# A change to a kernel

A Trainium2 kernel in raw Bass. Each change is traced through the code before it is run; then its result is given, and at the end why.

## The inputs

From the reference program:

~~~python
kernel_name = 'mk_dlrm_tower_d1_rec_r8_524a89'
~~~

The reference program's inputs, by name, type and shape:

~~~text
dense_ctx: float32 [512, 16]
ids: int32 [512, 39]
tbl_0: float32 [1250, 16]
tbl_1: float32 [1250, 16]
tbl_2: float32 [125000, 16]
tbl_3: float32 [1250, 16]
tbl_4: float32 [1250, 16]
tbl_5: float32 [125000, 16]
tbl_6: float32 [125000, 16]
tbl_7: float32 [12500, 16]
tbl_8: float32 [125000, 16]
tbl_9: float32 [1000, 16]
tbl_10: float32 [1000, 16]
tbl_11: float32 [125000, 16]
tbl_12: float32 [1000, 16]
tbl_13: float32 [1250, 16]
tbl_14: float32 [1000, 16]
tbl_15: float32 [12500, 16]
tbl_16: float32 [1250, 16]
tbl_17: float32 [125000, 16]
tbl_18: float32 [1000, 16]
tbl_19: float32 [12500, 16]
tbl_20: float32 [12500, 16]
tbl_21: float32 [12500, 16]
tbl_22: float32 [1000, 16]
tbl_23: float32 [12500, 16]
tbl_24: float32 [12500, 16]
tbl_25: float32 [1000, 16]
tbl_26: float32 [12500, 16]
tbl_27: float32 [1000, 16]
tbl_28: float32 [125000, 16]
tbl_29: float32 [1000, 16]
tbl_30: float32 [1000, 16]
tbl_31: float32 [1250, 16]
tbl_32: float32 [1000, 16]
tbl_33: float32 [1250, 16]
tbl_34: float32 [12500, 16]
tbl_35: float32 [1250, 16]
tbl_36: float32 [1250, 16]
tbl_37: float32 [1000, 16]
tbl_38: float32 [12500, 16]
W_top1: float32 [400, 512]
b_top1: float32 [512]
W_top2: float32 [512, 256]
b_top2: float32 [256]
W_top3: float32 [256, 1]
L0_rec_w0: float32 [1521, 128]
L0_rec_w1: float32 [4992, 128]
L0_rec_w2: float32 [4992, 128]
L0_rec_b0: float32 [128]
L0_rec_b1: float32 [128]
L0_rec_b2: float32 [128]
~~~

## The kernel

This version passes the check below. Parts that the changes do not touch are left out, as marked.

~~~python
import concourse.bass as bass
import numpy as np
from concourse import mybir
from contextlib import ExitStack
FIELDS = 39
EMB = 16
BATCH = 512
UNITS = 128
TOP1, TOP2 = 512, 256
CB = 32
CHUNKS = BATCH // CB
ROWS = CB * EMB
COLS = 128
TILES = ROWS // COLS
GATHERS = 10
SLOT_FIELDS = 128 // CB
LAST_SLOTS = FIELDS * CB - (GATHERS - 1) * 128
OFFSETS = (FIELDS + 1) // 2
PER_TILE = 128 // FIELDS
PAIR_OFFSETS = list(range(2, OFFSETS))
PAIR_TILES = len(PAIR_OFFSETS) // PER_TILE
PAIR_ROWS = PER_TILE * FIELDS
EXTRA = 128 - PAIR_ROWS
EXTRA_PAIRS = [(0, 0, 1, FIELDS - 1), (2, 2 * EXTRA, 2 * EXTRA + 1, 2 * EXTRA - 1)]
SQUARES = PAIR_TILES
PAIR_GROUPS = [[0, 1], [2, 3], [4, 5], [6]]
NP = len(PAIR_GROUPS)
PICKED = 3
SCRATCH_FIELDS = FIELDS + 5 * SLOT_FIELDS
DMA_SCRATCH = 4096
PER_BANK = 4
A_BANKS = 5
BANKS = -(-FIELDS // PER_BANK)
D_BANKS = BANKS - A_BANKS
A_FIELDS = A_BANKS * PER_BANK - 1
D_FIELDS = FIELDS - A_FIELDS
ADDS = A_BANKS - 1
LEFT = (D_FIELDS - 3, D_FIELDS - 2)
TOTAL = (D_FIELDS - 4) % PER_BANK
MERGES = 3
A_RING, D_RING = 2, 3
SUMS = 5
LEAD = 7
PATTERN = ["D", "A"] * 5
JOBS = []
for _it in range(CHUNKS + 1):
    JOBS += [(1, _it, _q) for _q in range(TILES)] if _it < CHUNKS else []
    JOBS += [(2, _it - 1, _q) for _q in range(TILES)] if _it else []
NJ = len(JOBS)
JOB_AT = {j: n for n, j in enumerate(JOBS)}
def step_at(it, q):
    return JOB_AT[(1, it, q) if q < TILES else (2, it - 1, q - TILES)]
FINISHES = [(0, 0, None, None), (0, 1, (0, 3), (0, 16)), (1, 0, (step_at(1, 0), 3), (step_at(1, 1), 0))]
for _it in range(1, CHUNKS + 1):
    if _it >= 2:
        _q = 0 if _it < CHUNKS else TILES
        FINISHES.append((2, _it - 2, (step_at(_it, _q), 3), (step_at(_it, _q + 1), 3)))
    if _it < CHUNKS - 1:
        FINISHES.append((0, _it + 1, (step_at(_it, 3), 0), (step_at(_it, 3), 14)))
    if _it < CHUNKS:
        FINISHES.append((1, _it, (step_at(_it, 4), 3), (step_at(_it, 5), 3 if _it < CHUNKS - 1 else 1)))
FINISHES.append((2, CHUNKS - 1, None, None))
FINISH_NO = {(k, c): f for f, (k, c, _, _) in enumerate(FINISHES)}
NORMS = [([(0, 0)], None, None, None), ([(0, 1)], (1, 1), (1, 0), (1, 4)),
         ([(1, 0)], (step_at(1, 1), 3), (step_at(1, 1), 1), (step_at(1, 1), 9))]
for _it in range(1, CHUNKS + 1):
    if _it < CHUNKS - 1:
        NORMS.append(([(0, _it + 1)], (step_at(_it, 4), 1), (step_at(_it, 4), 0), (step_at(_it, 4), 6)))
    _items = [(1, _it)] if _it < CHUNKS else []
    _items += [(2, _it - 2)] if _it >= 2 else []
    if _it == CHUNKS - 1:
        NORMS.append((_items, (step_at(_it, 5), 4), (step_at(_it, 5), 1), (step_at(_it, 5), 9)))
    else:
        NORMS.append((_items, (step_at(_it, 5), 7), (step_at(_it, 5), 3), (step_at(_it, 6), 2)))
NORMS.append(([(2, CHUNKS - 1)], None, None, None))
HALVES_AT = {}
for _b, (_items, _, _, _at) in enumerate(NORMS):
    for _k, _c in _items:
        if _at and _k < 2:
            if _c == (1 if _k == 0 else 0):
                HALVES_AT[_k + 1, _c] = (1, 3) if _k == 0 else (step_at(1, 1), 4)
            else:
                HALVES_AT[_k + 1, _c] = (step_at(_c - 1, 5), 0) if _k == 0 else \
                    (step_at(_c, 6), 1) if _c < CHUNKS - 1 else (step_at(_c, 5), 3)
NORM_NO = {item: b for b, (items, _, _, _) in enumerate(NORMS) for item in items}
PAIRS_AT, SQUARES_AT, PAIR_MATMULS_AT = {}, {}, {}
for _c in range(1, CHUNKS):
    _it = _c - 1
    if _it == 0:
        _made = []
        _summed = {(0, 0): [0, 1], (0, 2): [2, 3], (0, 4): [4, 5], (0, 6): [6]}
    else:
        _first = (step_at(_it, 0), 2) if _it == 1 else (step_at(_it - 1, 7), 12)
        _made = [_first, (step_at(_it, 0), 12), (step_at(_it, 1), 12 if _it > 1 else 17), (step_at(_it, 2), 5)]
        _summed = {(step_at(_it, 0), 5): [0], (step_at(_it, 0), 8): [1], (step_at(_it, 1), 1): [2],
                   (step_at(_it, 1), 4): [3], (step_at(_it, 2), 1): [4], (step_at(_it, 2), 4): [5],
                   (step_at(_it, 2), 8): [6]}
    if _it:
        SQUARES_AT[step_at(_it, 1), 3] = _c
    PAIRS_AT.update({at: (_c, p) for p, at in enumerate(_made)})
    PAIR_MATMULS_AT.update({at: (_c, tiles) for at, tiles in _summed.items()})
TURNS_AT = {((0, 4) if _c == 1 else (step_at(_c - 1, 3), 2)): _c for _c in range(1, CHUNKS)}
TURN_COPIES_AT = {((0, 2) if _c == 1 else (step_at(_c - 1, 3), 1)): _c for _c in range(1, CHUNKS)}
W_LOADS = {1: [(0, 16), (16, 28), (28, 39)], 2: [(0, 14), (14, 27), (27, 39)]}
W_PIECES = {1: [(0, 16), (16, 28), (28, 39)], 2: [(0, 7), (7, 14), (14, 21), (21, 27), (27, 33), (33, 39)]}
GATHERS_BEFORE = 7
# ... lines 107 to 109 left out
CTX_ROWS = 2 * 32 + EMB
CTX_STEP = step_at(5, 0)
TOP_AT = {(NJ - 1, 2): 0, (NJ - 1, 4): 1, (NJ - 1, 6): 2}
FEATURE_AT = [0, BATCH, 2 * BATCH + CB]
def cin_kernel(nc, idx_in, base_in, table, ctx_t, w0a, w0b, w1, w2, b0, b1, b2,
               w_top1, b_top1, w_top2, b_top2, w_top3, out):
    f32, f32r, i32 = mybir.dt.float32, mybir.dt.float32r, mybir.dt.int32
    ALU, ACT, AX = mybir.AluOpType, mybir.ActivationFunctionType, mybir.AxisListType
    F32_MAX = float(np.finfo(np.float32).max)
    scratch = nc.dram_tensor("x_scratch", [CHUNKS, SCRATCH_FIELDS * CB, EMB], f32, kind="Internal").ap()
    with ExitStack() as ctx:
        def sb(name, shape, dt=f32):
            return ctx.enter_context(nc.sbuf_tensor(name, shape, dt))
        def pb(name):
            return ctx.enter_context(nc.psum_tensor(name, [128, 512], f32))
        def sem(name):
            return ctx.enter_context(nc.semaphore(name))
        ids_sb = sb("ids_sb", [128, CHUNKS * GATHERS], i32)
        base_sb = sb("base_sb", [128, GATHERS], i32)
        idx = sb("idx", [128, 2, GATHERS], i32)
        gathered = sb("gathered", [128, 2, GATHERS, EMB])
        x_pairs = sb("x_pairs", [128, PAIR_TILES + 2, ROWS])
        x_rot = x_pairs[:, 0:PAIR_TILES, :]
        x_reps = [x_pairs[:, PAIR_TILES + i, :] for i in range(2)]
        x_rep = x_reps[0]
        z0 = sb("z0", [128, PAIR_TILES + 1, ROWS])
        w0_sb = sb("w0_sb", [128, PAIR_TILES + 1, UNITS])
        z0s = sb("z0s", [PAIR_ROWS, ROWS], f32r)
        w0s = sb("w0s", [PAIR_ROWS, UNITS], f32r)
        low_rows = sb("low_rows", [128, 2])
        ones = sb("ones", [128, 128])
        identity = sb("identity", [128, 128])
        w_raw = {k: sb(f"w{k}_raw", [128, FIELDS, UNITS]) for k in (1, 2)}
        w_hi = {k: sb(f"w{k}_hi", [128, FIELDS, UNITS], f32r) for k in (1, 2)}
        w_lo = {k: sb(f"w{k}_lo", [128, FIELDS, UNITS], f32r) for k in (1, 2)}
        t = sb("t", [128, 3, ROWS])
        squares = sb("squares", [128, ROWS])
        dsum = sb("dsum", [128, 3, CB])
        ssq = sb("ssq", [128, 3, CB])
        root = sb("root", [128, 3, CB])
        r_first = sb("r_first", [128, 3, CB])
        h = sb("h", [128, FEATURE_AT[2] + BATCH])
        prev = sb("prev", [128, 2, ROWS])
        prev_hi = {k: sb(f"prev{k}_hi", [128, 2, ROWS], f32r) for k in (1, 2)}
        prev_lo = {k: sb(f"prev{k}_lo", [128, 2, ROWS], f32r) for k in (1, 2)}
        x_col = sb("x_col", [128, 3, TILES, FIELDS + 1])
        sums = sb("sums", [128, SUMS, PER_BANK, UNITS])
        scaled = sb("scaled", [128, A_BANKS - 1, PER_BANK, UNITS])
        twice = scaled[0:FIELDS, 0, 0, 0:2 * FIELDS]
        turns = scaled[0:FIELDS, 1, 0:PICKED, :]
        w0b_sb = scaled[:, 2:4, :, :].rearrange("p a i u -> p (a i) u")[:, 0:PAIR_TILES, :]
        bias = sb("bias", [128, 3])
        top1c_sb = sb("top1c_sb", [CTX_ROWS, TOP1], f32r)
# ... lines 163 to 191 left out
        w_hi_made = {k: sem(f"w{k}_hi_made") for k in (1, 2)}
        w_lo_made = {k: sem(f"w{k}_lo_made") for k in (1, 2)}
        ones_made = sem("ones_made")
        identity_made = sem("identity_made")
# ... lines 196 to 198 left out
        x_squared = sem("x_squared")
        squares_hi_made = sem("squares_hi_made")
        twice_made = sem("twice_made")
        turns_made = sem("turns_made")
        picked = sem("picked")
        pairs_made = sem("pairs_made")
        pairs_summed = sem("pairs_summed")
        x_turn_done = sem("x_turn_done")
        x_col_made = sem("x_col_made")
        a_ready = sem("a_ready")
        a_scaled = sem("a_scaled")
        a_added = sem("a_added")
        d_ready = sem("d_ready")
        d_added = sem("d_added")
        merged = sem("merged")
        turn_done = sem("turn_done")
        biased = sem("biased")
        squared = sem("squared")
        values_summed = sem("values_summed")
        squares_summed = sem("squares_summed")
        norm_done = sem("norm_done")
        root_done = sem("root_done")
        root_tried = sem("root_tried")
        prev_first_made = sem("prev_first_made")
        prev_first_hi_made = sem("prev_first_hi_made")
# ... lines 224 to 234 left out
        top_bias_loaded = sem("top_bias_loaded")
        h1_ps = sem("h1_ps")
        h1_done = sem("h1_done")
        h2_ps = sem("h2_ps")
        h2_done = sem("h2_done")
        y_ps = sem("y_ps")
        y_done = sem("y_done")
        y_stored = sem("y_stored")
        PAIR_LOADS = [2 * PER_TILE + 3, 2 * PER_TILE + 3, PER_TILE, 0]
        NOT_LOADED = [PER_TILE + 2, 1, 0, 0]
        R_STEPS = 4
        TOP_LOADS = 2 * 3 + 2
        def a_fields_of(a):
            return min(PER_BANK, A_FIELDS - a * PER_BANK)
        def d_fields_of(d):
            return min(PER_BANK, D_FIELDS - d * PER_BANK)
        def d_count(n, d):
            return n * D_FIELDS + min(PER_BANK * (d + 1), D_FIELDS)
        def gathered_by(c):
            return 16 * GATHERS * (c // 2 + 1)
        def x_of(c, q, m):
            return x_col[:, c % 3, q, m:m + 1]
        def load_rows(queue, c, p, to, first, dims):
            rows = scratch[c, :, :].rearrange("(m b) e -> m (b e)", b=CB)
            at = rows[first:first + 1, :]
            queue.dma_start(to, bass.AP(at.tensor, at.offset, dims + [[1, ROWS]])).then_inc(pairs_loaded[p], 16)
        def load_reps(queue, c, p):
            for kk in range(PER_TILE):
                load_rows(queue, c, p, x_reps[p][kk * FIELDS:(kk + 1) * FIELDS, :], 0, [[ROWS, FIELDS]])
            load_rows(queue, c, p, x_reps[p][PAIR_ROWS:128, :], EXTRA_PAIRS[p][1], [[2 * ROWS, EXTRA]])
        def load_partners(queue, c, p):
            tiles = [i for i in PAIR_GROUPS[p] if c or i >= PICKED]
            if tiles:
                for kk in range(PER_TILE):
                    load_rows(queue, c, p, x_rot[kk * FIELDS:(kk + 1) * FIELDS, tiles[0]:tiles[0] + len(tiles), :],
                              PAIR_OFFSETS[PER_TILE * tiles[0] + kk], [[ROWS, FIELDS], [PER_TILE * ROWS, len(tiles)]])
            if p < 2:
                tile, _, *partners = EXTRA_PAIRS[p]
                for i, partner in enumerate(partners):
                    if tile + i in tiles:
                        load_rows(queue, c, p, x_rot[PAIR_ROWS:128, tile + i, :], partner, [[2 * ROWS, EXTRA]])
        def pairs_landed(c, p):
            return 16 * ((c + 1) * PAIR_LOADS[p] - NOT_LOADED[p])
        raws = {1: w1, 2: w2}
        def load_raw(queue, k, part):
            lo, hi = W_LOADS[k][part]
            queue.dma_start(w_raw[k][:, lo:hi, :], raws[k][:, lo:hi, :]).then_inc(w_loaded[k][part], 16)
        def bdim(ap):
            return ap.rearrange("p (b e) -> p b e", e=EMB)
        def feature_columns(items):
            k, c = items[0]
            first = h[:, FEATURE_AT[k] + c * CB:FEATURE_AT[k] + (c + 1) * CB]
            ats = [FEATURE_AT[k] + c * CB for k, c in items]
            steps = {b - a for a, b in zip(ats, ats[1:])} or {CB}
            assert len(steps) == 1
            return bass.AP(first.tensor, first.offset, [first.ap[0], [steps.pop(), len(items)], [1, CB]])
        block = ctx.enter_context(nc.Block())
        @block.gpsimd
        def _(pool):
            def make_rows(c):
                nc.gpsimd.tensor_tensor(out=idx[:, c % 2, :], in0=ids_sb[:, c * GATHERS:(c + 1) * GATHERS],
                                        in1=base_sb[:, :], op=ALU.add).then_inc(idx_made, 1)
            def start_chunk(c):
                if c >= 2:
                    pool.wait_ge(scratch_stored, (c - 1) * 48)
                pool.wait_ge(idx_made, c + 1)
            def gather(c, j):
                n = 128 if j < GATHERS - 1 else LAST_SLOTS
                nc.gpsimd.indirect_dma_start(
                    out=gathered[0:n, c % 2, j, :], out_offset=None, in_=table[:, :],
                    in_offset=bass.IndirectOffsetOnAxis(ap=idx[0:n, c % 2, j:j + 1], axis=0)
                ).then_inc(gather_done[c % 2], 16)
                if j == GATHERS // 2 and 1 <= c < CHUNKS - 1:
                    pool.wait_ge(gather_done[(c - 1) % 2], gathered_by(c - 1))
                    make_rows(c + 1)
            def add_bank(at):
                n, a = divmod(at, A_BANKS)
                if n >= NJ or a == 0:
                    return
                pool.wait_ge(a_scaled, at + 1)
                if a > 1:
                    pool.wait_ge(a_added, ADDS * n + a - 1)
                w = a_fields_of(a)
                nc.gpsimd.tensor_tensor(out=sums[:, n % SUMS, 0:w, :], in0=sums[:, n % SUMS, 0:w, :],
                                        in1=scaled[:, a - 1, 0:w, :], op=ALU.add).then_inc(a_added, 1)
            def low(k, c):
                pool.wait_ge(prev_hi_made[k], c + 1)
                nc.gpsimd.tensor_tensor(out=prev_lo[k][:, c % 2, :], in0=prev[:, k - 1, :],
                                        in1=prev_hi[k][:, c % 2, :].bitcast(f32),
                                        op=ALU.subtract).then_inc(prev_lo_made[k], 1)
            nc.gpsimd.memset(ones[:, :], 1.0).then_inc(ones_made, 1)
            pool.wait_ge(ones_made, 1)
            nc.gpsimd.affine_select(out=identity[:, :], in_=ones[:, :], pattern=[[-1, 128]], base=0,
                                    channel_multiplier=1, compare_op=ALU.is_equal,
                                    fill=0.0).then_inc(identity_made, 1)
            nc.gpsimd.memset(low_rows[:, :], -1.0).then_inc(low_rows_set, 1)
            for step, (col, base, sign) in enumerate(((0, -2 * FIELDS, 1), (1, -FIELDS, 1), (1, 2 * FIELDS - 1, -1))):
                pool.wait_ge(low_rows_set, step + 1)
                nc.gpsimd.affine_select(out=low_rows[:, col:col + 1], in_=low_rows[:, col:col + 1], pattern=[[0, 1]],
                                        base=base, channel_multiplier=sign, compare_op=ALU.is_ge,
                                        fill=0.0).then_inc(low_rows_set, 1)
            pool.wait_ge(ids_loaded, 32)
            make_rows(0)
            make_rows(1)
            start_chunk(0)
            for j in range(GATHERS):
                gather(0, j)
            start_chunk(1)
            for j in range(GATHERS):
                gather(1, j)
            start_chunk(2)
            for j in range(GATHERS_BEFORE):
                gather(2, j)
            for at in range(LEAD):
                add_bank(at)
            for n in range(NJ):
                k, c, q = JOBS[n]
                it, place = (c, q) if k == 1 else (c + 1, q + TILES)
                per_step = 3 if it == 0 else 2
                first = place * per_step if it + 2 < CHUNKS else GATHERS
                if it == 0:
                    first += GATHERS_BEFORE
                elif it + 2 < CHUNKS and place == 0:
                    start_chunk(it + 2)
                for a in range(A_BANKS):
                    add_bank(A_BANKS * n + LEAD + a)
                    if 1 <= a <= per_step and first + a - 1 < GATHERS:
                        gather(it + 2, first + a - 1)
                    for item, at in HALVES_AT.items():
                        if at == (n, a):
                            low(*item)
        @block.sync
        def _(sp):
            def store_chunk(c):
                g = gathered[:, c % 2, :, :]
                dst = scratch[c, :, :]
                full = (GATHERS - 1) * 128
                sp.wait_ge(gather_done[c % 2], gathered_by(c))
                sp.dma_start(dst[0:full, :].rearrange("(j p) e -> p j e", p=128),
                             g[:, 0:GATHERS - 1, :]).then_inc(scratch_stored, 16)
                sp.dma_start(dst[full:full + LAST_SLOTS, :].rearrange("(j p) e -> p j e", p=LAST_SLOTS),
                             g[0:LAST_SLOTS, GATHERS - 1:GATHERS, :]).then_inc(scratch_stored, 16)
                sp.dma_start(dst[FIELDS * CB:SCRATCH_FIELDS * CB, :].rearrange("(j p) e -> p j e", p=128),
                             g[:, 0:5, :]).then_inc(scratch_stored, 16)
# ... lines 379 to 381 left out
            for c in range(CHUNKS):
# ... lines 383 to 396 left out
                if c == 4:
                    sp.wait_ge(w_lo_made[1], len(W_PIECES[1]))
                    sp.wait_ge(w_lo_made[2], len(W_PIECES[2]))
                    sp.wait_ge(ctx_cleared, 1)
                    for row in range(0, CTX_ROWS, 32):
# ... lines 402 to 411 left out
        def _(act):
            def split_high(k, piece):
                lo, hi = W_PIECES[k][piece]
                part = [first <= lo < last for first, last in W_LOADS[k]].index(True)
                act.wait_ge(w_loaded[k][part], 16)
                nc.scalar.activation(w_hi[k][:, lo:hi, :], w_raw[k][:, lo:hi, :], ACT.Copy).then_inc(w_hi_made[k], 1)
            def scale_bank(at):
                n, a = divmod(at, A_BANKS)
                if n >= NJ:
                    return
                k, c, q = JOBS[n]
                act.wait_ge(a_ready, at + 1)
                if a == 0:
                    if n >= SUMS:
                        act.wait_ge(turn_done, n - SUMS + 1)
                    to = sums[:, n % SUMS, :, :]
                else:
                    if n >= 1:
                        act.wait_ge(a_added, ADDS * (n - 1) + a)
                    to = scaled[:, a - 1, :, :]
                for i in range(a_fields_of(a)):
                    op = nc.scalar.activation(to[:, i, :], bank_a[at % A_RING][:, i * UNITS:(i + 1) * UNITS], ACT.Copy,
                                              scale=x_of(c, q, a * PER_BANK + i))
                op.then_inc(a_scaled, 1)
            def copy_x(c):
                act.wait_ge(x_turn_done, c + 1)
                if c >= 3:
                    act.wait_ge(d_added, d_count(JOB_AT[2, c - 3, TILES - 1], D_BANKS - 1))
                nc.scalar.activation(x_col[:, c % 3, :, :], x_turned.rearrange("p (q m) -> p q m", m=FIELDS + 1),
                                     ACT.Copy).then_inc(x_col_made, 1)
            def square_x(c):
                act.wait_ge(pairs_loaded[0], pairs_landed(c, 0))
                if c:
                    act.wait_ge(pairs_made, c * NP)
                    act.wait_ge(pairs_summed, c)
                nc.scalar.activation(z0[0:PAIR_ROWS, SQUARES, :], x_rep[0:PAIR_ROWS, :],
                                     ACT.Square).then_inc(x_squared, 1)
                act.wait_ge(x_squared, c + 1)
                nc.scalar.activation(z0s[:, :], z0[0:PAIR_ROWS, SQUARES, :], ACT.Copy).then_inc(squares_hi_made, 1)
# ... lines 451 to 468 left out
            def roots(b):
                ks = [k for k, _ in NORMS[b][0]]
                act.wait_ge(norm_done, b + 1)
                act.wait_ge(root_tried, 1)
                if b:
                    act.wait_ge(r_step, b * R_STEPS)
                nc.scalar.activation(root[:, ks[0]:ks[-1] + 1, :],
                                     norm2[:, ks[0] * CB:(ks[-1] + 1) * CB].rearrange("p (k b) -> p k b", b=CB),
                                     ACT.Sqrt).then_inc(root_done, 1)
            def high(k, c):
                act.wait_ge(prev_made[k], c + 1)
                nc.scalar.activation(prev_hi[k][:, c % 2, :], prev[:, k - 1, :],
                                     ACT.Copy).then_inc(prev_hi_made[k], 1)
# ... lines 482 to 498 left out
            act.wait_ge(twice_made, 1)
            def turned_by(first, dims):
                at = twice[:, first:]
                return bass.AP(at.tensor, at.offset, [at.ap[0]] + dims)
# ... lines 503 to 520 left out
            for p in range(1, NP - 1):
                load_partners(act, 0, p)
            act.wait_ge(bias_loaded, 48)
            copy_x(0)
            square_x(0)
            finish(0, 0)
            roots(0)
            act.wait_ge(prev_first_made, 1)
            nc.scalar.activation(prev_hi[1][:, 0, 0:COLS], prev[:, 0, 0:COLS], ACT.Copy).then_inc(prev_first_hi_made, 1)
            act.wait_ge(prev_made[1], 1)
            nc.scalar.activation(prev_hi[1][:, 0, COLS:ROWS], prev[:, 0, COLS:ROWS],
                                 ACT.Copy).then_inc(prev_hi_made[1], 1)
            for at in range(LEAD):
                scale_bank(at)
                if at == LEAD - 2:
                    square_x(1)
            for n in range(NJ):
                for a in range(A_BANKS):
                    scale_bank(A_BANKS * n + LEAD + a)
                    if (n, a) in W2_HIGH_AT:
                        split_high(2, W2_HIGH_AT[n, a])
                    if (n, a) in TURN_COPIES_AT:
                        copy_x(TURN_COPIES_AT[n, a])
                    if (n, a) in SQUARES_AT:
                        square_x(SQUARES_AT[n, a])
                    if (n, a) == (CTX_STEP, 1):
                        act.wait_ge(top_loaded, TOP_LOADS * 16)
                        nc.scalar.activation(ctx_sb[:, :], ctx_raw, ACT.Copy).then_inc(ctx_hi_made, 1)
                    if (n, a) == (CTX_STEP, 2):
                        nc.scalar.activation(top1c_sb[:, :], top1c_raw, ACT.Copy).then_inc(ctx_hi_made, 1)
                    for b, (_, _, at, _) in enumerate(NORMS):
                        if at == (n, a):
                            roots(b)
                    for k, c, at, _ in FINISHES:
                        if at == (n, a):
                            finish(k, c)
# ... lines 557 to 574 left out
        def _(pe):
            def three_terms(bank, k, c, q, m, count):
                at = slice(q * COLS, (q + 1) * COLS)
                lo, hi = prev_lo[k][:, c % 2, at], prev_hi[k][:, c % 2, at]
                to = bank[:, 0:count * UNITS]
                w_h = w_hi[k][:, m:m + count, :].rearrange("p m u -> p (m u)")
                w_l = w_lo[k][:, m:m + count, :].rearrange("p m u -> p (m u)")
                nc.tensor.matmul(to, lo, w_h, start=True, stop=False)
                nc.tensor.matmul(to, hi, w_l, start=False, stop=False)
                return nc.tensor.matmul(to, hi, w_h, start=False, stop=True)
            def bank_for_act(at):
                n, a = divmod(at, A_BANKS)
                if n >= NJ:
                    return
                k, c, q = JOBS[n]
                if n == 0:
                    m = a * PER_BANK
                    pe.wait_ge(w_lo_made[1], 1 + sum(m >= lo for lo, _ in W_PIECES[1][1:]))
                if (k, c, q) == (2, 0, 0) and a == 0:
                    pe.wait_ge(w_lo_made[2], len(W_PIECES[2]))
                if n == 0 and a == 0:
                    pe.wait_ge(prev_first_lo_made, 1)
                elif a == 0 and q == (1 if (k, c) == (1, 0) else 0):
                    pe.wait_ge(prev_lo_made[k], c + 1)
                if at >= A_RING:
                    pe.wait_ge(a_scaled, at - A_RING + 1)
                three_terms(bank_a[at % A_RING], k, c, q, a * PER_BANK, a_fields_of(a)).then_inc(a_ready, 1)
            def bank_for_dve(n, d):
                k, c, q = JOBS[n]
                at = D_BANKS * n + d
                if n == 0:
                    pe.wait_ge(w_lo_made[1], len(W_PIECES[1]))
                if at >= D_RING:
                    was, bank = divmod(at - D_RING, D_BANKS)
                    if bank == D_BANKS - 1:
                        pe.wait_ge(merged, MERGES * (was + 1))
                    else:
                        pe.wait_ge(d_added, d_count(was, bank))
                three_terms(bank_d[at % D_RING], k, c, q, A_FIELDS + d * PER_BANK,
                            d_fields_of(d)).then_inc(d_ready, 1)
            def turn_sums(n):
                k, c, q = JOBS[n]
                pe.wait_ge(merged, MERGES * (n + 1))
                if q == 0 and n >= TILES:
                    k, c, _ = JOBS[n - 1]
                    pe.wait_ge(squared, FINISH_NO[k, c] + 1)
                nc.tensor.transpose(turned[:, q * COLS:(q + 1) * COLS], sums[:, n % SUMS, TOTAL, :],
                                    identity[:, :]).then_inc(turn_done, 1)
            def turn_x(c):
                pe.wait_ge(pairs_loaded[0], pairs_landed(c, 0))
                if c:
                    pe.wait_ge(x_col_made, c)
                if begun["norms"]:
                    pe.wait_ge(h_ready, begun["norms"])
                begun["turns"] += 1
                for q in range(TILES):
                    op = nc.tensor.transpose(x_turned[:, q * (FIELDS + 1):(q + 1) * (FIELDS + 1)],
                                             x_rep[0:FIELDS + 1, q * COLS:(q + 1) * COLS],
                                             identity[0:FIELDS + 1, 0:FIELDS + 1])
                op.then_inc(x_turn_done, 1)
            def pair_matmul(c, tile):
                group = [p for p in range(NP) if tile in PAIR_GROUPS[p]][0]
                if tile == 0 and c:
                    pe.wait_ge(squared, FINISH_NO[0, c - 1] + 1)
                if tile == PAIR_GROUPS[group][0]:
                    pe.wait_ge(pairs_made, c * NP + group + 1)
                rows = 128 if tile <= EXTRA_PAIRS[-1][0] + 1 else PAIR_ROWS
                if tile == SQUARES:
                    nc.tensor.matmul(acc0[:, :], w0s[:, :], z0s[:, :], start=False, stop=True).then_inc(pairs_summed, 1)
                else:
                    nc.tensor.matmul(acc0[:, :], w0_sb[0:rows, tile, :], z0[0:rows, tile, :],
                                     start=(tile == 0), stop=False)
            def norms(b):
                items = NORMS[b][0]
                ks = [k for k, _ in items]
                pe.wait_ge(squares_summed, max(FINISH_NO[item] for item in items) + 1)
                if b:
                    pe.wait_ge(h_ready, b)
                pe.wait_ge(x_col_made, begun["turns"])
                begun["norms"] += 1
                nc.tensor.matmul(norm2[:, ks[0] * CB:(ks[-1] + 1) * CB], ones[:, :],
                                 ssq[:, ks[0]:ks[-1] + 1, :].rearrange("p k b -> p (k b)"),
                                 start=True, stop=True).then_inc(norm_done, 1)
            def pick(tile):
                nc.tensor.matmul(bank_d[tile][:, :], turns[:, tile, :], x_rep[0:FIELDS, :],
                                 start=True, stop=True).then_inc(picked, 1)
            def keep_busy(count):
                for _ in range(count):
                    nc.tensor.matmul(turned[:, :], ones[:, :], w_raw[1][:, 0:4, :].rearrange("p m u -> p (m u)"),
                                     start=True, stop=True)
# ... lines 665 to 671 left out
            pe.wait_ge(turns_made, 2 * PICKED)
            pe.wait_ge(pairs_loaded[0], pairs_landed(0, 0))
            for tile in range(PICKED):
                pick(tile)
            turn_x(0)
            pe.wait_ge(w0_folded, 1)
            pe.wait_ge(w0s_made, 1)
            for tile in range(PAIR_TILES + 1):
                pair_matmul(0, tile)
            keep_busy(2)
            norms(0)
            keep_busy(2)
            for at in range(LEAD):
                bank_for_act(at)
            N1, N2 = TOP1 // 128, TOP2 // 128
            tops = [acc0, bank_a[0], bank_a[1], bank_d[0]]
            feats = [(top1c_sb, ctx_sb[:, :])] + \
                    [(top1_sb[:, k, :], h[:, FEATURE_AT[k]:FEATURE_AT[k] + BATCH]) for k in range(3)]
            def top1(n, k):
                w, x = feats[k]
                return nc.tensor.matmul(tops[n][:, :], w[:, n * 128:(n + 1) * 128], x, start=(k == 0), stop=(k == 3))
            for n in range(NJ):
                d = a = 0
                for place, whose in enumerate(PATTERN):
                    if whose == "D":
                        bank_for_dve(n, d)
                        d += 1
                    else:
                        bank_for_act(A_BANKS * n + LEAD + a)
                        a += 1
                    if place == 5 and n:
                        turn_sums(n - 1)
                    if (n, place) in TOP_AT:
                        pe.wait_ge(top_loaded, TOP_LOADS * 16)
                        pe.wait_ge(ctx_made, 2)
                        pe.wait_ge(h_ready, len(NORMS) - 2)
                        pe.wait_ge(squared, FINISH_NO[0, CHUNKS - 1] + 1)
                        top1(0, TOP_AT[n, place])
                    if (n, place) in TURNS_AT:
                        turn_x(TURNS_AT[n, place])
                    if (n, place) in PAIR_MATMULS_AT:
                        c, tiles = PAIR_MATMULS_AT[n, place]
                        for tile in tiles:
                            pair_matmul(c, tile)
                    for b, (_, at, _, _) in enumerate(NORMS):
                        if at == (n, place):
                            norms(b)
            pe.wait_ge(a_scaled, A_BANKS * NJ)
            for k in range(3):
                top1(1, k)
# ... lines 722 to 724 left out
            norms(len(NORMS) - 1)
            pe.wait_ge(d_added, NJ * D_FIELDS)
            for k in range(3):
                top1(3, k)
            pe.wait_ge(h_ready, len(NORMS))
            for n in range(N1):
                top1(n, 3).then_inc(h1_ps, 1)
# ... lines 732 to 745 left out
        def _(dve):
            def split_low(k, piece):
                lo, hi = W_PIECES[k][piece]
                dve.wait_ge(w_hi_made[k], piece + 1)
                nc.vector.tensor_tensor(out=w_lo[k][:, lo:hi, :], in0=w_raw[k][:, lo:hi, :],
                                        in1=w_hi[k][:, lo:hi, :].bitcast(f32),
                                        op=ALU.subtract).then_inc(w_lo_made[k], 1)
            def make_pairs(c, p):
                tiles = PAIR_GROUPS[p]
                count = len(tiles)
                if p == NP - 1:
                    dve.wait_ge(squares_hi_made, c + 1)
                    nc.vector.scalar_tensor_tensor(out=z0s[:, :], in0=z0s[:, :].bitcast(f32),
                                                   scalar=low_rows[0:PAIR_ROWS, 0:1], in1=z0[0:PAIR_ROWS, SQUARES, :],
                                                   op0=ALU.mult, op1=ALU.add).then_inc(pairs_made, 1)
                    return
                dve.wait_ge(pairs_loaded[p], pairs_landed(c, p))
# ... lines 763 to 765 left out
                if c == 0 and p < 2:
# ... lines 767 to 771 left out
                    mult.then_inc(pairs_made, 1)
                    return
                nc.vector.tensor_tensor(out=z0[0:rows, tiles[0]:tiles[0] + count, :],
                                        in0=x_reps[min(p, 1)][0:rows, :].unsqueeze(1).to_broadcast([rows, count, ROWS]),
                                        in1=x_rot[0:rows, tiles[0]:tiles[0] + count, :],
                                        op=ALU.mult).then_inc(pairs_made, 1)
            def taken(n, u):
                d, i = divmod(u, PER_BANK)
                return bank_d[(D_BANKS * n + d) % D_RING][:, i * UNITS:(i + 1) * UNITS]
            def add_field(n, u):
                k, c, q = JOBS[n]
                d, i = divmod(u, PER_BANK)
                if i == 0:
                    dve.wait_ge(d_ready, D_BANKS * n + d + 1)
                if u < PER_BANK:
                    dve.wait_ge(a_added, ADDS * (n + 1))
                elif u < D_FIELDS - 1:
                    dve.wait_ge(d_added, n * D_FIELDS + u + 1 - PER_BANK)
                else:
                    dve.wait_ge(merged, MERGES * n + 1)
                total = sums[:, n % SUMS, TOTAL if u == D_FIELDS - 1 else u % PER_BANK, :]
                nc.vector.scalar_tensor_tensor(
                    out=taken(n, u) if u in LEFT else total, in0=taken(n, u), scalar=x_of(c, q, A_FIELDS + u),
                    in1=total, op0=ALU.mult, op1=ALU.add).then_inc(d_added, 1)
            def merge(n, step):
                first, second = LEFT
                total = sums[:, n % SUMS, TOTAL, :]
                other = sums[:, n % SUMS, (D_FIELDS - 1) % PER_BANK, :]
                if step == 0:
                    dve.wait_ge(d_added, n * D_FIELDS + first + 1)
                    out, in0, in1 = total, taken(n, first), total
                elif step == 1:
                    dve.wait_ge(d_added, n * D_FIELDS + second + 1)
                    out, in0, in1 = taken(n, second), taken(n, second), other
                else:
                    dve.wait_ge(d_added, (n + 1) * D_FIELDS)
                    dve.wait_ge(merged, MERGES * n + 2)
                    out, in0, in1 = total, taken(n, second), total
                nc.vector.tensor_tensor(out=out, in0=in0, in1=in1, op=ALU.add).then_inc(merged, 1)
            def sum_values(k, c):
                dve.wait_ge(biased, FINISH_NO[k, c] + 1)
                nc.vector.tensor_reduce(dsum[:, k, :], bdim(t[:, k, :]), AX.X, ALU.add).then_inc(values_summed, 1)
            def sum_squares(k, c):
                dve.wait_ge(squared, FINISH_NO[k, c] + 1)
                nc.vector.tensor_reduce(ssq[:, k, :], bdim(squares[:, :]), AX.X, ALU.add).then_inc(squares_summed, 1)
            def span_of(b):
                ks = [k for k, _ in NORMS[b][0]]
                return slice(ks[0], ks[-1] + 1)
            def reciprocal_step(b, step):
# ... lines 821 to 826 left out
                if step == 1:
                    sq = norm2[:, s.start * CB:s.stop * CB].rearrange("p (k b) -> p k b", b=CB)
                    nc.vector.scalar_tensor_tensor(out=r[:, s, :], in0=sq, scalar=F32_MAX, in1=r_first[:, s, :],
                                                   op0=ALU.min, op1=ALU.mult).then_inc(r_step, 1)
                if step == 2:
                    nc.vector.scalar_tensor_tensor(out=r[:, s, :], in0=r[:, s, :], scalar=-0.5, in1=r_first[:, s, :],
                                                   op0=ALU.mult, op1=ALU.mult).then_inc(r_step, 1)
                if step == 3:
                    nc.vector.scalar_tensor_tensor(out=r[:, s, :], in0=r[:, s, :], scalar=1.5, in1=r_first[:, s, :],
                                                   op0=ALU.add, op1=ALU.mult).then_inc(r_step, 1)
            def features(b):
                s = span_of(b)
                dve.wait_ge(r_step, (b + 1) * R_STEPS)
                dve.wait_ge(values_summed, max(FINISH_NO[item] for item in NORMS[b][0]) + 1)
                nc.vector.tensor_tensor(out=feature_columns(NORMS[b][0]), in0=r[:, s, :], in1=dsum[:, s, :],
                                        op=ALU.mult).then_inc(h_ready, 1)
            def make_prev(b, k, c):
                dve.wait_ge(r_step, (b + 1) * R_STEPS)
                if c:
                    dve.wait_ge(prev_lo_made[k], c)
                if c >= 2:
                    dve.wait_ge(d_ready, D_BANKS * (JOB_AT[k, c - 2, TILES - 1] + 1))
                nc.vector.tensor_tensor(out=bdim(prev[:, k - 1, :]), in0=bdim(t[:, k - 1, :]),
                                        in1=r[:, k - 1, :].unsqueeze(2).to_broadcast([128, CB, EMB]),
                                        op=ALU.mult).then_inc(prev_made[k], 1)
# ... lines 852 to 856 left out
            nc.vector.tensor_tensor(out=w0_sb[:, 0:PAIR_TILES, :], in0=w0_sb[:, 0:PAIR_TILES, :],
                                    in1=w0b_sb[:, :, :], op=ALU.add).then_inc(w0_folded, 1)
            dve.wait_ge(w0s_hi_made, 1)
            dve.wait_ge(low_rows_set, 4)
            nc.vector.scalar_tensor_tensor(out=w0s[:, :], in0=w0s[:, :].bitcast(f32), scalar=low_rows[0:PAIR_ROWS, 1:2],
                                           in1=w0_sb[0:PAIR_ROWS, SQUARES, :], op0=ALU.mult,
                                           op1=ALU.add).then_inc(w0s_made, 1)
            dve.wait_ge(gather_done[0], gathered_by(0))
            for piece in range(len(W_PIECES[1])):
# ... lines 866 to 873 left out
            def first_prev(columns, made):
                examples = slice(columns.start // EMB, columns.stop // EMB)
                count = examples.stop - examples.start
                nc.vector.tensor_tensor(out=bdim(prev[:, 0, columns]), in0=bdim(t[:, 0, columns]),
                                        in1=r[:, 0, examples].unsqueeze(2).to_broadcast([128, count, EMB]),
                                        op=ALU.mult).then_inc(made, 1)
            def first_low(columns, made):
                nc.vector.tensor_tensor(out=prev_lo[1][:, 0, columns], in0=prev[:, 0, columns],
                                        in1=prev_hi[1][:, 0, columns].bitcast(f32),
                                        op=ALU.subtract).then_inc(made, 1)
# ... lines 884 to 895 left out
            def clear_ctx():
                dve.wait_ge(w_lo_made[1], len(W_PIECES[1]))
                nc.vector.memset(w_raw[1][0:96, 12:20, :], 0.0).then_inc(ctx_cleared, 1)
            def split_ctx(at):
                dve.wait_ge(ctx_hi_made, at + 1)
                dve.wait_ge(lows_of_made, 3)
                out, raw = ((ctx_sb, ctx_raw), (top1c_sb, top1c_raw))[at]
                nc.vector.scalar_tensor_tensor(out=out[:, :], in0=out[:, :].bitcast(f32),
                                               scalar=lows_of[0:CTX_ROWS, at:at + 1], in1=raw,
                                               op0=ALU.mult, op1=ALU.add).then_inc(ctx_made, 1)
            for n in range(NJ):
                for u in range(D_FIELDS):
# ... lines 908 to 942 left out
def kernel(**inputs):
    import concourse.bacc as bacc
    from concourse.bass_utils import run_bass_kernel_spmd
    def lay(a):
        return np.ascontiguousarray(a)
# ... lines 948 to 950 left out
    def slots(a):
        a = a.reshape(CHUNKS, CB, FIELDS).transpose(0, 2, 1)
        a = np.concatenate([a, np.zeros((CHUNKS, slot_fields - FIELDS, CB), a.dtype)], axis=1)
        a = a.reshape(CHUNKS, GATHERS, SLOT_FIELDS * CB)
        return lay(a.transpose(2, 0, 1).reshape(128, CHUNKS * GATHERS))
# ... lines 956 to 975 left out
    def units_first(w):
        return lay(w.reshape(FIELDS, UNITS, UNITS).transpose(1, 0, 2))
# ... lines 978 to 996 left out
    args = [nc.dram_tensor(f"in_{name}", a.shape, mybir.dt.from_np(a.dtype), kind="ExternalInput").ap()
            for name, a in arrays.items()]
    args.append(nc.dram_tensor("scores", (1, BATCH), mybir.dt.float32, kind="ExternalOutput").ap())
# ... lines 1000 to 1003 left out
~~~

## The check

Each version is built for the chip and then run in the instruction-level simulator with its race detector on. The run must end, and the outputs must be finite and agree with the reference within bounds. A version can fail by a data race, a semaphore race, a deadlock, NaN or inf, wrong values, a read of memory that it has not written, or a refusal by the build. The simulator fills memory that was never written with NaN and refuses most reads of bytes that still belong to an earlier tile. The race detector takes semaphore waits and drains, with what follows from them, as order. Queue order serves between TensorE's matmuls and transposes, except in the row-tile case below; on another engine it does not order a compute instruction's write after an earlier compute instruction's read, whatever the distance. It also counts as data races, when nothing orders them, two engines on one PSUM bank and 32-partition quadrant, reads included; two matmuls from different row tiles of one tiling mode into one bank and quadrant; and two Pool instructions in which different Q7 cores both read or both write the same 16 partitions, the cores being counted from each operand's start partition. A wait on an engine's compute instruction covers its earlier compute instructions. Most reads of SBUF or PSUM bytes last written under another tensor's name are refused, padding included.

## Change 1, to the kernel above

~~~diff
--- before.py
+++ after.py
@@ -34,13 +34,12 @@
 D_BANKS = BANKS - A_BANKS
 A_FIELDS = A_BANKS * PER_BANK - 1
 D_FIELDS = FIELDS - A_FIELDS
-ADDS = A_BANKS - 1
 LEFT = (D_FIELDS - 3, D_FIELDS - 2)
 TOTAL = (D_FIELDS - 4) % PER_BANK
 MERGES = 3
 A_RING, D_RING = 2, 3
 SUMS = 5
-LEAD = 7
+LEAD, FAR_LEAD = 7, 13
 PATTERN = ["D", "A"] * 5
 JOBS = []
 for _it in range(CHUNKS + 1):
@@ -48,6 +47,28 @@
     JOBS += [(2, _it - 1, _q) for _q in range(TILES)] if _it else []
 NJ = len(JOBS)
 JOB_AT = {j: n for n, j in enumerate(JOBS)}
+FAR_FROM, FAR_TO = 11, NJ - 12
+LEADS = [min(max(LEAD, LEAD + n - 5), FAR_LEAD, max(LEAD, FAR_LEAD + FAR_TO - n)) for n in range(NJ + 1)]
+FAR_ADDS = {1: A_BANKS, 2: A_BANKS + 1}
+def is_far(n):
+    return FAR_FROM <= n <= FAR_TO
+def a_first(n):
+    return A_BANKS * n + LEADS[n]
+def a_count(n):
+    return a_first(n + 1) - a_first(n) if n + 1 < NJ else A_BANKS
+ADDS_BEHIND = {at: [] for at in range(A_BANKS * NJ)}
+for _n in range(NJ):
+    for _a in range(1, A_BANKS):
+        if not is_far(_n):
+            ADDS_BEHIND[A_BANKS * _n + _a].append((_n, _a))
+        elif _a in FAR_ADDS:
+            ADDS_BEHIND[A_BANKS * _n + A_BANKS - 1 + FAR_ADDS[_a]].append((_n, _a))
+ADDED = {}
+for _at in range(A_BANKS * NJ):
+    for _add in ADDS_BEHIND[_at]:
+        ADDED[_add] = len(ADDED) + 1
+def added_all(n):
+    return ADDED[n, max(FAR_ADDS) if is_far(n) else A_BANKS - 1]
 def step_at(it, q):
     return JOB_AT[(1, it, q) if q < TILES else (2, it - 1, q - TILES)]
 FINISHES = [(0, 0, None, None), (0, 1, (0, 3), (0, 16)), (1, 0, (step_at(1, 0), 3), (step_at(1, 1), 0))]
@@ -56,7 +77,7 @@
         _q = 0 if _it < CHUNKS else TILES
         FINISHES.append((2, _it - 2, (step_at(_it, _q), 3), (step_at(_it, _q + 1), 3)))
     if _it < CHUNKS - 1:
-        FINISHES.append((0, _it + 1, (step_at(_it, 3), 0), (step_at(_it, 3), 14)))
+        FINISHES.append((0, _it + 1, (step_at(_it, 3), 0), (step_at(_it, 3), 8)))
     if _it < CHUNKS:
         FINISHES.append((1, _it, (step_at(_it, 4), 3), (step_at(_it, 5), 3 if _it < CHUNKS - 1 else 1)))
 FINISHES.append((2, CHUNKS - 1, None, None))
@@ -65,7 +86,7 @@
          ([(1, 0)], (step_at(1, 1), 3), (step_at(1, 1), 1), (step_at(1, 1), 9))]
 for _it in range(1, CHUNKS + 1):
     if _it < CHUNKS - 1:
-        NORMS.append(([(0, _it + 1)], (step_at(_it, 4), 1), (step_at(_it, 4), 0), (step_at(_it, 4), 6)))
+        NORMS.append(([(0, _it + 1)], (step_at(_it, 3), 9), (step_at(_it, 4), 0), (step_at(_it, 4), 4)))
     _items = [(1, _it)] if _it < CHUNKS else []
     _items += [(2, _it - 2)] if _it >= 2 else []
     if _it == CHUNKS - 1:
@@ -80,8 +101,8 @@
             if _c == (1 if _k == 0 else 0):
                 HALVES_AT[_k + 1, _c] = (1, 3) if _k == 0 else (step_at(1, 1), 4)
             else:
-                HALVES_AT[_k + 1, _c] = (step_at(_c - 1, 5), 0) if _k == 0 else \
-                    (step_at(_c, 6), 1) if _c < CHUNKS - 1 else (step_at(_c, 5), 3)
+                HALVES_AT[_k + 1, _c] = (step_at(_c - 1, 4), 3) if _k == 0 else \
+                    (step_at(_c, 7), 0) if _c < CHUNKS - 1 else (step_at(_c, 5), 3)
 NORM_NO = {item: b for b, (items, _, _, _) in enumerate(NORMS) for item in items}
 PAIRS_AT, SQUARES_AT, PAIR_MATMULS_AT = {}, {}, {}
 for _c in range(1, CHUNKS):
@@ -139,7 +160,14 @@
         low_rows = sb("low_rows", [128, 2])
         ones = sb("ones", [128, 128])
         identity = sb("identity", [128, 128])
-        w_raw = {k: sb(f"w{k}_raw", [128, FIELDS, UNITS]) for k in (1, 2)}
+        used = 28
+        with ExitStack() as first_life:
+            w_raw = {k: first_life.enter_context(nc.sbuf_tensor(f"w{k}_raw", [128, FIELDS, UNITS], f32)) for k in (1, 2)}
+        scaled_odd = []
+        for k in (1, 2):
+            sb(f"raw_rows{k}", [128, used, UNITS])
+            scaled_odd.append(sb(f"scaled_odd{k}", [128, 2, PER_BANK, UNITS]))
+            sb(f"raw_rest{k}", [128, FIELDS - used - 2 * PER_BANK, UNITS])
         w_hi = {k: sb(f"w{k}_hi", [128, FIELDS, UNITS], f32r) for k in (1, 2)}
         w_lo = {k: sb(f"w{k}_lo", [128, FIELDS, UNITS], f32r) for k in (1, 2)}
         t = sb("t", [128, 3, ROWS])
@@ -208,6 +236,7 @@
         a_ready = sem("a_ready")
         a_scaled = sem("a_scaled")
         a_added = sem("a_added")
+        pair_added = [sem(f"pair_added{parity}") for parity in range(2)]
         d_ready = sem("d_ready")
         d_added = sem("d_added")
         merged = sem("merged")
@@ -244,6 +273,15 @@
         NOT_LOADED = [PER_TILE + 2, 1, 0, 0]
         R_STEPS = 4
         TOP_LOADS = 2 * 3 + 2
+        def scaled_of(n, a):
+            if n < FAR_FROM or n % 2 == 0:
+                return scaled[:, a - 1, :, :]
+            return scaled_odd[(a - 1) // 2][:, (a - 1) % 2, :, :]
+        def pair_of(n, a):
+            first = scaled[:, a - 1:a + 1, :, :] if n % 2 == 0 else scaled_odd[(a - 1) // 2][:, :, :, :]
+            return first.rearrange("p a i u -> p (a i u)")[:, 0:(PER_BANK + a_fields_of(A_BANKS - 1)) * UNITS]
+        def pairs_added_by(n):
+            return 16 * ((n - FAR_FROM) // 2 + 1)
         def a_fields_of(a):
             return min(PER_BANK, A_FIELDS - a * PER_BANK)
         def d_fields_of(d):
@@ -307,16 +345,23 @@
                 if j == GATHERS // 2 and 1 <= c < CHUNKS - 1:
                     pool.wait_ge(gather_done[(c - 1) % 2], gathered_by(c - 1))
                     make_rows(c + 1)
-            def add_bank(at):
+            def add_banks(at):
+                if at >= A_BANKS * NJ:
+                    return
                 n, a = divmod(at, A_BANKS)
-                if n >= NJ or a == 0:
-                    return
-                pool.wait_ge(a_scaled, at + 1)
-                if a > 1:
-                    pool.wait_ge(a_added, ADDS * n + a - 1)
-                w = a_fields_of(a)
-                nc.gpsimd.tensor_tensor(out=sums[:, n % SUMS, 0:w, :], in0=sums[:, n % SUMS, 0:w, :],
-                                        in1=scaled[:, a - 1, 0:w, :], op=ALU.add).then_inc(a_added, 1)
+                if is_far(n) and a == A_BANKS - 1:
+                    pool.wait_ge(a_scaled, at + 1)
+                    nc.gpsimd.dma_start(pair_of(n, 1), pair_of(n, 3), accum_op=ALU.add).then_inc(pair_added[n % 2], 16)
+                for n, a in ADDS_BEHIND[at]:
+                    if is_far(n):
+                        pool.wait_ge(pair_added[n % 2], pairs_added_by(n))
+                    else:
+                        pool.wait_ge(a_scaled, at + 1)
+                    if a > 1:
+                        pool.wait_ge(a_added, ADDED[n, a - 1])
+                    w = PER_BANK if is_far(n) else a_fields_of(a)
+                    nc.gpsimd.tensor_tensor(out=sums[:, n % SUMS, 0:w, :], in0=sums[:, n % SUMS, 0:w, :],
+                                            in1=scaled_of(n, a)[:, 0:w, :], op=ALU.add).then_inc(a_added, 1)
             def low(k, c):
                 pool.wait_ge(prev_hi_made[k], c + 1)
                 nc.gpsimd.tensor_tensor(out=prev_lo[k][:, c % 2, :], in0=prev[:, k - 1, :],
@@ -345,8 +390,8 @@
             start_chunk(2)
             for j in range(GATHERS_BEFORE):
                 gather(2, j)
-            for at in range(LEAD):
-                add_bank(at)
+            for at in range(LEADS[0]):
+                add_banks(at)
             for n in range(NJ):
                 k, c, q = JOBS[n]
                 it, place = (c, q) if k == 1 else (c + 1, q + TILES)
@@ -356,10 +401,12 @@
                     first += GATHERS_BEFORE
                 elif it + 2 < CHUNKS and place == 0:
                     start_chunk(it + 2)
-                for a in range(A_BANKS):
-                    add_bank(A_BANKS * n + LEAD + a)
-                    if 1 <= a <= per_step and first + a - 1 < GATHERS:
-                        gather(it + 2, first + a - 1)
+                begin = 1 if n < FAR_FROM else 3
+                for a in range(max(a_count(n), A_BANKS)):
+                    if a < a_count(n):
+                        add_banks(a_first(n) + a)
+                    if begin <= a < begin + per_step and first + a - begin < GATHERS:
+                        gather(it + 2, first + a - begin)
                     for item, at in HALVES_AT.items():
                         if at == (n, a):
                             low(*item)
@@ -426,9 +473,15 @@
                         act.wait_ge(turn_done, n - SUMS + 1)
                     to = sums[:, n % SUMS, :, :]
                 else:
-                    if n >= 1:
-                        act.wait_ge(a_added, ADDS * (n - 1) + a)
-                    to = scaled[:, a - 1, :, :]
+                    was = n - 1 if n < FAR_FROM else n - 2
+                    if n == FAR_FROM:
+                        act.wait_ge(w_lo_made[1], len(W_PIECES[1]))
+                        act.wait_ge(w_lo_made[2], len(W_PIECES[2]))
+                    elif is_far(was) and a > max(FAR_ADDS):
+                        act.wait_ge(pair_added[was % 2], pairs_added_by(was))
+                    elif was >= 0:
+                        act.wait_ge(a_added, ADDED[was, a] if (was, a) in ADDED else added_all(was))
+                    to = scaled_of(n, a)
                 for i in range(a_fields_of(a)):
                     op = nc.scalar.activation(to[:, i, :], bank_a[at % A_RING][:, i * UNITS:(i + 1) * UNITS], ACT.Copy,
                                               scale=x_of(c, q, a * PER_BANK + i))
@@ -530,13 +583,14 @@
             act.wait_ge(prev_made[1], 1)
             nc.scalar.activation(prev_hi[1][:, 0, COLS:ROWS], prev[:, 0, COLS:ROWS],
                                  ACT.Copy).then_inc(prev_hi_made[1], 1)
-            for at in range(LEAD):
+            for at in range(LEADS[0]):
                 scale_bank(at)
-                if at == LEAD - 2:
+                if at == LEADS[0] - 2:
                     square_x(1)
             for n in range(NJ):
-                for a in range(A_BANKS):
-                    scale_bank(A_BANKS * n + LEAD + a)
+                for a in range(max(a_count(n), A_BANKS)):
+                    if a < a_count(n):
+                        scale_bank(a_first(n) + a)
                     if (n, a) in W2_HIGH_AT:
                         split_high(2, W2_HIGH_AT[n, a])
                     if (n, a) in TURN_COPIES_AT:
@@ -681,7 +735,7 @@
             keep_busy(2)
             norms(0)
             keep_busy(2)
-            for at in range(LEAD):
+            for at in range(LEADS[0]):
                 bank_for_act(at)
             N1, N2 = TOP1 // 128, TOP2 // 128
             tops = [acc0, bank_a[0], bank_a[1], bank_d[0]]
@@ -697,8 +751,10 @@
                         bank_for_dve(n, d)
                         d += 1
                     else:
-                        bank_for_act(A_BANKS * n + LEAD + a)
-                        a += 1
+                        until = a + 1 if place < len(PATTERN) - 1 else a_count(n)
+                        while a < until:
+                            bank_for_act(a_first(n) + a)
+                            a += 1
                     if place == 5 and n:
                         turn_sums(n - 1)
                     if (n, place) in TOP_AT:
@@ -784,7 +840,7 @@
                 if i == 0:
                     dve.wait_ge(d_ready, D_BANKS * n + d + 1)
                 if u < PER_BANK:
-                    dve.wait_ge(a_added, ADDS * (n + 1))
+                    dve.wait_ge(a_added, added_all(n))
                 elif u < D_FIELDS - 1:
                     dve.wait_ge(d_added, n * D_FIELDS + u + 1 - PER_BANK)
                 else:
~~~

### Trace

1. The diff, hunk by hunk:
- Constants: `ADDS` goes; `LEAD, FAR_LEAD = 7, 13`.
- Schedule tables: `LEADS`, `is_far`, `a_first`, `a_count`, `ADDS_BEHIND`, `ADDED`.
- `FINISHES` for kind 0: DVE place 14 becomes 8.
- `NORMS` for kind 0: PE (step 3, 9), DVE (step 4, 4).
- `HALVES_AT`: k=1 at (step 4, 3), k=2 at (step 7, 0).
- SBUF: `w_raw` gets a short life; `raw_rows`, `scaled_odd` and `raw_rest` follow.
- Semaphores `pair_added[0..1]`.
- Helpers `scaled_of`, `pair_of`, `pairs_added_by`.
- Pool: `add_banks` with an accumulating DMA; loops and gather places.
- ACT: reuse waits; loops.
- PE: leads. DVE: `added_all(n)`.

2. Numbers. CHUNKS=16, TILES=4, NJ=128, A_BANKS=D_BANKS=5, A_FIELDS=19, D_FIELDS=20, FAR_TO=116. `LEADS` is 7 for n=0..5, 8 at 6, 13 at 11..116, 12 at 117, 7 from 122. `a_count` is 6 for n=5..10, 4 for n=116..121, else 5. `a_first` is 7, 12, ..., 32, 38, ..., 68 (n=11), ..., 593 (116), 597 (117), 617 (122), 642 (127). The ranges join without gap, and indices of 640 and above return. Every bank is issued once on PE, ACT and Pool. PE's last A place drains `while a < until`, which covers counts 4 and 6.

3. SBUF sizes. One raw tensor is 39*512 = 19968 bytes per partition. Its replacement is 14336 + 4096 + 1536 = 19968, so two sets fill exactly the freed span, in the same order. `scaled_odd` lies on fields 28..35. Who still reads or writes those as `w_raw`? `split_high` and `split_low` do. Before job 11's first odd write, `act.wait_ge(w_lo_made[1], ...)` and the same for 2 require every low piece; each follows its high piece and load. `keep_busy` reads fields 0:4. `clear_ctx` writes 12:20. The views for the top weights are in left-out lines; the visible 12:20 and `used = 28` give no conflict, and the unseen part is not guessed. `raw_rows` and `raw_rest` are never accessed.

4. Can ACT hang on `w_lo_made[2]`? Bank 56 (job 11, a=1) is scaled in loop 9. PE already needs the same full count at job 8, bank 40. That demand is earlier, so nothing new is asked.

5. The DMA. `pair_of(n, 1)` and `pair_of(n, 3)` are each [128, 7*128], fp32, 3584 bytes. Source banks 3 and 4 have 4+3 fields, all written; destination banks 1 and 2 are full. The eighth field stays bank 2's own value. Adds a=1 and a=2 with w=4 then give the whole sum. The Trainium skill's DMA page allows accumulation only from GpSimd, and this one is issued there. It also warns that nothing holds the destination between the accumulate's read and write: are there other accesses? ACT's writes precede through `a_scaled >= at+1` at bank 4; Pool's adds wait `pair_added`.

6. `pair_added` counts. n=11: 16; n=13: 32; n=12: 16; n=14: 32; n=116: 16*53, and the even far jobs 12..116 number 53. Could two DMAs of one parity be in flight? DMA n is at 5n+4; Pool waits for it at 5n+9; DMA n+2 is at 5n+14. At 5n+9, DMA n+1 is issued first, on the other semaphore. Partial counts of two transfers never mix.

7. Order of adds. (10,1..4) at 51..54; (11,1) at 64, (11,2) at 65. At the end: (117,1..3) at 586..588, then 589 holds (116,1), (117,4), and 590 holds (116,2). `ADDED` numbers them in the same walk Pool makes. Job 116's DVE wait uses (116,2), the latest. Add a=2 waits for add a=1 of its job. Add a=1 in a far job reads the ACT-written `sums`; Pool's wait at 5n+4 covers bank a=0.

8. Buffer reuse on ACT. Jobs below 11 wait for n-1 in `scaled`. Job 11 goes to `scaled_odd`; job 12 waits `ADDED[10, a]`, the last user of `scaled`. Job 13: a=1,2 wait `ADDED[11, a]`, a=3,4 wait for pair count 16, which covers the DMA's source reads. Job 118: a=3 waits 848, a=1 waits `ADDED[116,1]`. Job 119: was=117 is not far, its four adds exist, same `scaled_odd`. No overwrite escapes.

9. Does the longer lead overrun the five `sums` slots? In loop n, ACT reaches job n+3, a=0 at bank 5n+15 and waits `turn_done >= n-1`. PE has issued `turn_sums(n-2)` in loop n-1. Slot n-2 is therefore merged and turned, and no later PE place is needed.

10. Cycles between ACT and Pool. ACT bank 5m+1 needs `ADDED[m-2,1]`, which Pool does at 5m-1, asking `a_scaled >= 5m`: satisfied. Bank 5m+2 needs Pool's 5m, which asks no new scale. Banks 5m+3 and 5m+4 need DMA m-2 from 5m-6. The dependency always points backwards. DVE job n needs Pool's bank 5n+10, in loop n-1.

11. Moved norms. PE now waits in (step 3, 9) for `squares_summed`, made at DVE around (step 3, 8); all five D banks of that job are issued by place 8. ACT's finish at (step 3, 0) and `copy_x` at (step 3, 1) precede; the latter needs `turn_x` at (step 3, 2). ACT roots at (step 4, 0) then follow. `finish`, the ACT calls of `high` and the DVE dispatch are left out; their exact offsets are not asserted.

12. Halves. For c=2, `low` is at (8,3) and job 12's bank 60 is issued in loop 9, a=4. In the middle, job J's first bank falls in loop J-3 = step(c-1,5), place 5, after (step 4, 3). At that point ACT has scaled bank 5n+16 before the halves. For k=2, c=14: low at loop 115, bank 600 in loop 117. For c=15: low at (121,3), bank 620 in loop 122, a=3. All supply precedes demand. `make_prev` keeps its waits on the older lows and D matmuls, and A matmuls of those jobs come earlier still on PE.

13. `x_col`: the chunk's copy is at (step 3, 1), its first scaling in loop step 5. PE's `norms` still waits `x_col_made` for every begun turn, now at (step 3, 9), before that chunk's matmuls, so ACT's read is ordered through `a_ready`. Slot c%3 is rewritten only after `d_added` of job (2, c-3, 3), which implies its ACT reads.

14. Gathers from n=11 use a=3,4, within max(a_count, 5)=5; places 0..4 still issue ten. `start_chunk` keeps its wait. A second user of Pool's queue does not alter `gather_done`.

15. Weighing: no visible race, cycle or wrong index was found. The riskiest new access is ACT writing job n+2's banks over the accumulating DMA's buffers; `act.wait_ge(pair_added[was % 2], pairs_added_by(was))` and the `ADDED` wait close it. Remaining doubt lies in the left-out top views in `w_raw` above field 28 and the DVE dispatch. The forecast is a pass.

Verdict before the run: it passes the check (chance of passing: 80 in 100).

### Result

The version passed the check. It also gave the right result on a Trainium2 chip.

## Why change 1 passed

A near version failed with a semaphore race:

~~~text
SemaphoreRace: Pool (I-329) waits for semaphore $139 pair_added >= 16, which can be met by Pool (I-325) (incremented it to 16) and also by Pool (I-327) (incremented it to 32): on hardware the wait may pass after either.
~~~

From that version to this one:

~~~diff
--- before.py
+++ after.py
@@ -237,5 +237,5 @@
         a_scaled = sem("a_scaled")
         a_added = sem("a_added")
-        pair_added = sem("pair_added")
+        pair_added = [sem(f"pair_added{parity}") for parity in range(2)]
         d_ready = sem("d_ready")
         d_added = sem("d_added")
@@ -282,5 +282,5 @@
             return first.rearrange("p a i u -> p (a i u)")[:, 0:(PER_BANK + a_fields_of(A_BANKS - 1)) * UNITS]
         def pairs_added_by(n):
-            return 16 * (n - FAR_FROM + 1)
+            return 16 * ((n - FAR_FROM) // 2 + 1)
         def a_fields_of(a):
             return min(PER_BANK, A_FIELDS - a * PER_BANK)
@@ -352,8 +352,8 @@
                 if is_far(n) and a == A_BANKS - 1:
                     pool.wait_ge(a_scaled, at + 1)
-                    nc.gpsimd.dma_start(pair_of(n, 1), pair_of(n, 3), accum_op=ALU.add).then_inc(pair_added, 16)
+                    nc.gpsimd.dma_start(pair_of(n, 1), pair_of(n, 3), accum_op=ALU.add).then_inc(pair_added[n % 2], 16)
                 for n, a in ADDS_BEHIND[at]:
                     if is_far(n):
-                        pool.wait_ge(pair_added, pairs_added_by(n))
+                        pool.wait_ge(pair_added[n % 2], pairs_added_by(n))
                     else:
                         pool.wait_ge(a_scaled, at + 1)
@@ -479,5 +479,5 @@
                         act.wait_ge(w_lo_made[2], len(W_PIECES[2]))
                     elif is_far(was) and a > max(FAR_ADDS):
-                        act.wait_ge(pair_added, pairs_added_by(was))
+                        act.wait_ge(pair_added[was % 2], pairs_added_by(was))
                     elif was >= 0:
                         act.wait_ge(a_added, ADDED[was, a] if (was, a) in ADDED else added_all(was))
~~~

The easiest place to break is the count of the accumulating DMAs. `add_banks` issues the DMA of far job n at bank 5n+4. Pool waits for it only at 5n+9, where the DMA of job n+1 is issued first. Two transfers can therefore be in flight at that wait.

In the near version both incremented one `pair_added`. Its message says that the wait for 16 can be met by I-325, which brought it to 16, or by I-327, which brought it to 32. These are likely the DMAs of jobs 11 and 12, with I-329 the wait before add (11, 1). The Trainium skill's DMA page gives the rule and the harm: each engine posts its own +1, so two DMAs in flight on one semaphore can fill a count before the first has landed.

Here `.then_inc(pair_added[n % 2], 16)` separates neighbours, and `pairs_added_by` counts per parity: 16 for jobs 11 and 12, 32 for 13 and 14. The next DMA of the same parity is issued at 5n+14, after Pool's wait at 5n+9, so each threshold has one source.

ACT's reuse of banks 3 and 4 waits on the same parity semaphore, and banks 1 and 2 wait for their adds through `ADDED`. The first writes of `scaled_odd` follow all low pieces of both weights.

The trace in hindsight. The forecast was right. Step 6 decided it: it put the wait at 5n+9, the neighbour's DMA before it and the same-parity DMA at 5n+14, and concluded that partial counts never mix. That is the fault of the near version. Step 15 ranked ACT's buffer reuse as the riskiest access instead; step 8 had closed that too.

Step 3 left open the top-layer views in the old `w_raw` span, and step 11 left out `finish` and the DVE dispatch. The checker's pass settles these for the checker, and the chip run gave the right result there.

To carry over. When a change puts accumulating DMAs in flight one job ahead of their wait, check that a DMA that a wait does not count increments that wait's semaphore only if it is ordered after the wait or after the increments that the wait counts, and that each threshold counts only that semaphore's own transfers.
